# State-space mixer, then top-k attention with head mixing, over 32 sequences

A Trainium2 kernel in raw Bass, and a series of changes to it. Each change is traced through the code, then its result is given.

The kernel runs two phases in hand-synchronised engine streams, passing `x_mid` through DRAM between them. In the attention phase every engine walks `PERIODS`, which the Tensor and Vector streams divide into `BEATS`, with different sequences in the front, middle and back stages of one period. The Tensor engine forms queries, keys, scores, mixed heads and projections in eight PSUM banks named `FRONT`, `MIX`, `ATB` and `BACK`, and the Scalar and Vector engines move the results to SBUF. Scores are copied to `SN`, regrouped by DMA into `T8`, mixed across heads, masked, ranked and exponentiated, then mixed back and multiplied with `V`. Counting semaphores such as `s_made`, `s_kept`, `attended` and `ctx_gated` order each producer with its consumer and protect reused banks.

## The inputs

The reference program's inputs, by name, type and shape:

~~~text
L0_attn_x: float32 [32, 256, 128]
L0_attn_W_in: float32 [256, 128]
L0_attn_conv_w: float32 [128, 4]
L0_attn_conv_b: float32 [128]
L0_attn_W_dt: float32 [128, 128]
L0_attn_b_dt: float32 [128]
L0_attn_A_log: float32 [128, 16]
L0_attn_Bp: float32 [128, 16]
L0_attn_Cp: float32 [128, 16]
L0_attn_Dp: float32 [128]
L0_attn_W_out: float32 [128, 128]
L0_ffn_w1_w: float32 [512, 128]
L0_ffn_w1_s: float32 [512]
L0_ffn_w2_w: float32 [512, 128]
L0_ffn_w2_s: float32 [512]
L0_ffn_h1_w: float32 [512, 512]
L0_ffn_h1_s: float32 [512]
L0_ffn_h2_w: float32 [512, 512]
L0_ffn_h2_s: float32 [512]
L0_ffn_w3_w: float32 [128, 512]
L0_ffn_w3_s: float32 [128]
L1_attn_Wq: float32 [128, 1024]
L1_attn_Wk: float32 [128, 1024]
L1_attn_Wv: float32 [128, 1024]
L1_attn_W_pre_th: float32 [16, 16]
L1_attn_W_post_th: float32 [16, 16]
L1_attn_mem_k: float32 [16, 4, 64]
L1_attn_mem_v: float32 [16, 4, 64]
L1_attn_head_scale_params: float32 [1, 16, 1, 1]
L1_attn_Wg: float32 [128, 1024]
L1_attn_bg: float32 [1024]
L1_attn_Wo: float32 [1024, 128]
L1_ffn_w1_w: float32 [512, 128]
L1_ffn_w1_s: float32 [512]
L1_ffn_w2_w: float32 [512, 128]
L1_ffn_w2_s: float32 [512]
L1_ffn_h1_w: float32 [512, 512]
L1_ffn_h1_s: float32 [512]
L1_ffn_h2_w: float32 [512, 512]
L1_ffn_h2_s: float32 [512]
L1_ffn_w3_w: float32 [128, 512]
L1_ffn_w3_s: float32 [128]
~~~

## The kernel

This version passes the check below. Parts that the changes do not touch are left out, as marked.

~~~python
from contextlib import ExitStack
import numpy as np
import concourse.bass as bass
from concourse import mybir
F32 = mybir.dt.float32
ALU = mybir.AluOpType
ACT = mybir.ActivationFunctionType
AXIS = mybir.AxisListType
P = 128
SEQS, SEQ = 32, 256
STATES, TAPS = 16, 4
HID = 512
HC = HID // P
HEADS, DH, MEM, TOPK = 16, 64, 4, 64
INNER = HEADS * DH
IC = INNER // P
KEYS = MEM + SEQ
QG = P // HEADS
GROUPS = SEQ // QG
QUADS = GROUPS // 4
QK_SCALE = 10.0
LN_EPS = 1e-5
NORM_EPS = 1e-12
MASKED = float(np.finfo(np.float32).min)
HALF = GROUPS // 2
W_LO, W_HI = MEM + P, KEYS
EXP_LN, SILU, GELU = "natural_log_exp_and_others", "silu_and_others", "gelu_and_others"
def seen_by(group):
    return MEM + QG * (group + 1)
class Room:
    def __init__(self, nc, ctx):
        self.nc, self.ctx = nc, ctx
    def sem(self, name):
        return self.ctx.enter_context(self.nc.semaphore(name))
    def sems(self, name, n):
        return [self.sem(f"{name}{i}") for i in range(n)]
    def sb(self, name, shape):
        return self.ctx.enter_context(self.nc.sbuf_tensor(name, shape, F32))
    def sbs(self, name, shape, n):
        return [self.sb(f"{name}{i}", shape) for i in range(n)]
class Root:
    STEPS = 4
    def __init__(self, sems, name):
        self.logged = sems.sem(name + "_logged")
        self.guessed = sems.sem(name + "_guessed")
        self.stepped = sems.sem(name + "_stepped")
    def act_guess(self, act, k, v, y, t):
        act.activation(t, v, ACT.Ln).then_inc(self.logged, 1)
        act.wait_ge(self.logged, k + 1)
        act.activation(y, t, ACT.Exp, scale=-0.5).then_inc(self.guessed, 1)
    def pool_step(self, pool, k, v, y, t):
        pool.wait_ge(self.guessed, k + 1)
        pool.tensor_tensor(t, y, y, ALU.mult).then_inc(self.stepped, 1)
        pool.wait_ge(self.stepped, 4 * k + 1)
        pool.tensor_tensor(t, t, v, ALU.mult).then_inc(self.stepped, 1)
        pool.wait_ge(self.stepped, 4 * k + 2)
        pool.tensor_scalar(t, t, -0.5, 1.5, ALU.mult, ALU.add).then_inc(self.stepped, 1)
        pool.wait_ge(self.stepped, 4 * k + 3)
        pool.tensor_tensor(y, y, t, ALU.mult).then_inc(self.stepped, 1)
class Norm:
# ... lines 61 to 78 left out
    def pe_mean(self, pe, bank, r):
        pe.matmul(bank[:, 0:SEQ], self.meanmat[:], r, start=True, stop=True).then_inc(self.averaged, 1)
    def dve_centre(self, dve, k, bank, r):
        k += self.base
        dve.wait_ge(self.averaged, k + 1)
        dve.tensor_tensor(self.cen[:], r, bank[:, 0:SEQ], ALU.subtract).then_inc(self.centred, 1)
    def act_square(self, act, k):
        k += self.base
        act.wait_ge(self.centred, k + 1)
        act.activation(self.sq[:], self.cen[:], ACT.Square).then_inc(self.squared, 1)
    def pe_var(self, pe, k, bank):
        k += self.base
        pe.wait_ge(self.squared, k + 1)
        pe.matmul(bank[:, 0:1], self.sq[:, 0:P], self.meanmat[:, 0:1], start=True, stop=True)
        pe.matmul(bank[:, 1:2], self.sq[:, P:2 * P], self.meanmat[:, 0:1], start=True, stop=True).then_inc(self.varied, 1)
    def dve_lift(self, dve, k, bank):
        k += self.base
        dve.wait_ge(self.varied, k + 1)
        dve.tensor_scalar(self.var[:], bank[:, 0:2], LN_EPS, None, ALU.add).then_inc(self.lifted, 1)
    def act_root(self, act, k):
        k += self.base
        act.wait_ge(self.lifted, k + 1)
        self.root.act_guess(act, k, self.var[:], self.rs[:], self.t[:])
    def pool_root(self, pool, k):
        k += self.base
        self.root.pool_step(pool, k, self.var[:], self.rs[:], self.t[:])
    def pe_spread(self, pe, k, bank):
        k += self.base
        pe.wait_ge(self.root.stepped, Root.STEPS * (k + 1))
        for t in range(2):
            last = pe.matmul(bank[:, t * P:(t + 1) * P], self.rs[:, t:t + 1].to_broadcast([P, P]), self.ident[:],
                             start=True, stop=True)
        last.then_inc(self.spread, 1)
    def dve_finish(self, dve, k, bank, result):
        k += self.base
        dve.wait_ge(self.spread, k + 1)
        dve.tensor_tensor(result, self.cen[:], bank[:, 0:SEQ], ALU.mult).then_inc(self.normed, 1)
# ... lines 116 to 136 left out
    def weigh(self, room):
        shapes = {"w1": [P, HID], "w2": [P, HID], "h1": [P, HC, HID], "h2": [P, HC, HID], "w3": [P, HC, P],
                  "s": [P, 4 * HC + 1]}
        self.w = {k: room.sb(f"w_{self.name}{k}", shape) for k, shape in shapes.items()}
    def hidden(self, room):
        self.a, self.b = room.sb(f"{self.name}_a", [P, HC, SEQ]), room.sb(f"{self.name}_b", [P, HC, SEQ])
    def load(self, queue, d, sem):
        for k, t in self.w.items():
            queue.dma_start(t[:], d[self.name + k]).then_inc(sem, 16)
    def scale(self, k, m):
        return self.w["s"][:, k * HC + m:k * HC + m + 1]
    def pe_in(self, pe, layer, half, x, made):
        o = self.banks[layer][half]
        for m in range(2):
            c = (2 * half + m) * P
            last = pe.matmul(o[:, m * SEQ:(m + 1) * SEQ], self.w[layer][:, c:c + P], x, start=True, stop=True)
        last.then_inc(made, 1)
    def pe_w1(self, pe, half, x):
        self.pe_in(pe, "w1", half, x, self.w1_made)
    def act_silu(self, act, k, half):
        k += self.base
        act.wait_ge(self.w1_made, 2 * k + half + 1)
        o = self.banks["w1"][half]
        for m in range(2):
            mm = 2 * half + m
            last = act.activation(self.a[:, mm, :], o[:, m * SEQ:(m + 1) * SEQ], ACT.Silu, scale=self.scale(0, mm))
        last.then_inc(self.silu_made, 1)
    def pe_w2(self, pe, half, x):
        self.pe_in(pe, "w2", half, x, self.w2_made)
# ... lines 166 to 175 left out
    def pe_hidden(self, pe, layer, m, src, made, ready=None):
        o = self.banks[layer][m // 2]
        for c in range(HC):
            if ready and c % 2 == 0:
                pe.wait_ge(ready[0], ready[1] + c // 2 + 1)
            last = pe.matmul(o[:, (m % 2) * SEQ:(m % 2 + 1) * SEQ], self.w[layer][:, c, m * P:(m + 1) * P], src[:, c, :],
                             start=c == 0, stop=c == HC - 1)
        if m % 2:
            last.then_inc(made, 1)
    def pe_h1(self, pe, k, m):
        k += self.base
        self.pe_hidden(pe, "h1", m, self.a, self.h1_made, (self.gated, 2 * k) if m == 0 else None)
    def act_h1(self, act, k, half):
        k += self.base
        act.wait_ge(self.h1_made, 2 * k + half + 1)
        o = self.banks["h1"][half]
        for m in range(2):
            mm = 2 * half + m
            last = act.activation(self.b[:, mm, :], o[:, m * SEQ:(m + 1) * SEQ], ACT.Gelu, scale=self.scale(2, mm))
        last.then_inc(self.h1_kept, 1)
    def pe_h2(self, pe, k, m):
        k += self.base
        self.pe_hidden(pe, "h2", m, self.b, self.h2_made, (self.h1_kept, 2 * k) if m == 0 else None)
    def act_h2(self, act, k, half):
        k += self.base
        act.wait_ge(self.h2_made, 2 * k + half + 1)
        o = self.banks["h2"][half]
        for m in range(2):
            mm = 2 * half + m
            last = act.activation(self.a[:, mm, :], o[:, m * SEQ:(m + 1) * SEQ], ACT.Gelu, scale=self.scale(3, mm))
        last.then_inc(self.h2_kept, 1)
    def pe_w3(self, pe, k):
        k += self.base
        o = self.banks["w3"][0]
        for c in range(HC):
            if c % 2 == 0:
                pe.wait_ge(self.h2_kept, 2 * k + c // 2 + 1)
            last = pe.matmul(o[:, 0:SEQ], self.w["w3"][:, c, :], self.a[:, c, :], start=c == 0, stop=c == HC - 1)
        last.then_inc(self.w3_made, 1)
    def dve_add(self, dve, k, x, r):
        k += self.base
        dve.wait_ge(self.w3_made, k + 1)
        dve.scalar_tensor_tensor(out=r, in0=self.banks["w3"][0][:, 0:SEQ], scalar=self.w["s"][:, 4 * HC:4 * HC + 1], in1=x,
                                 op0=ALU.mult, op1=ALU.add).then_inc(self.added, 1)
class Shared:
    def __init__(self, nc, ctx, d):
        room = self.room = Room(nc, ctx)
        self.d = d
        self.bank = [ctx.enter_context(nc.psum_tensor(f"bank{i}", [P, 512], F32)) for i in range(8)]
        self.x_mid = nc.dram_tensor("x_mid", [P, SEQS * SEQ], F32).ap()
# ... lines 226 to 240 left out
    def load_block1(self, queue):
        parts = {"wq": self.wq, "wk": self.wk, "wv": self.wv, "wg": self.wg, "wo": self.wo, "esel": self.esel,
                 "mask": self.mask, "hv": self.hv, "mk": self.mk}
        for name, t in parts.items():
            queue.dma_start(t[:], self.d[name]).then_inc(self.weights1_in, 16)
        self.f1.load(queue, self.d, self.weights1_in)
    WEIGHTS1 = 16 * (9 + 6)
def mixer_phase(nc, sh, ctx):
# ... lines 249 to 261 left out
    NX, ND = 4, 8
# ... lines 263 to 281 left out
    YBANK, FBANK, OBANK, LBANK = bank[0:2], bank[5], bank[6], bank[7]
    ON_DVE = [s for s in range(STATES) if s % 3 == 2]
    ON_PE = [s for s in range(STATES) if s % 3 != 2]
    PARTS = 1 + len(ON_DVE)
    PERIODS = SEQS + 4
    def seq(b):
        return 0 <= b < SEQS
# ... lines 289 to 305 left out
    def tensor(pe):
# ... lines 307 to 313 left out
        def mix(b, s):
            pe.wait_ge(scanned, b * STATES + s + 1)
            if s == 0 and b >= 2:
                pe.wait_ge(z_made, b - 1)
            pe.matmul(YBANK[b % 2][:, 0:SEQ], mix_d[:, s, :], hs[(b * STATES + s) % ND][:], start=s == 0, stop=False).then_inc(summed, 1)
        def mix_end(b):
            pe.wait_ge(y_parted, PARTS * (b + 1))
            pe.matmul(YBANK[b % 2][:, 0:SEQ], ident[:], part_y[b % 2][:], start=False, stop=True).then_inc(y_made, 1)
        for p in range(PERIODS):
            f, s_, o, n, l = p, p - 1, p - 2, p - 3, p - 4
            for t in range(STATES):
# ... lines 325 to 335 left out
                if t == 1 and seq(f):
# ... lines 337 to 340 left out
                    for k in range(TAPS):
                        pe.matmul(FBANK[:, 0:SEQ], w_conv[:, k, :], x[:, 1 + k:1 + k + SEQ], start=k == 0, stop=k == TAPS - 1)
                    pe.matmul(FBANK[:, SEQ:2 * SEQ], w_res[:], x[:, 4:], start=True, stop=True).then_inc(conved, 1)
                if t == 2 and seq(n):
                    if n:
# ... lines 346 to 349 left out
                if t == 3 and seq(f):
                    pe.wait_ge(sres_made, f + 1)
                    pe.matmul(FBANK[:, 0:SEQ], w_dt[:], xc[f % 2][:], start=True, stop=True).then_inc(dt_made, 1)
                if t == 3 and seq(o):
                    pe.wait_ge(z_made, o + 1)
                    pe.matmul(OBANK[:, 0:SEQ], w_out[:], z[:], start=True, stop=True).then_inc(projected, 1)
                if t == 4 and seq(l):
                    nb.pe_var(pe, l, LBANK)
# ... lines 358 to 381 left out
        def decay(b, s):
            j = b * STATES + s
            if s == 0:
                act.wait_ge(delta_made, b + 1)
            if j >= ND:
                act.wait_ge(scanned, j - ND + 1)
            act.activation(dA[j % ND][:], delta[b % 2][:], ACT.Exp, scale=neg_a[:, s:s + 1]).then_inc(decayed, 1)
# ... lines 389 to 445 left out
    def vector(dve):
# ... lines 447 to 458 left out
        def scan(b, s):
            j = b * STATES + s
            if s == 0:
                dve.wait_ge(dx_made, b + 1)
            dve.wait_ge(decayed, j + 1)
            was = j - ND
            if was >= 0 and was % STATES in ON_PE:
                dve.wait_ge(summed, was // STATES * len(ON_PE) + ON_PE.index(was % STATES) + 1)
            dve.tensor_tensor_scan(hs[j % ND][:], dA[j % ND][:], dx[b % 2][:], 0.0, ALU.mult, ALU.add).then_inc(scanned, 1)
        def part(b, s):
            dve.wait_ge(scanned, b * STATES + s + 1)
            dve.wait_ge(y_parted, PARTS * b + 1 + ON_DVE.index(s))
            dve.scalar_tensor_tensor(out=part_y[b % 2][:], in0=hs[(b * STATES + s) % ND][:], scalar=bc[:, s:s + 1],
                                     in1=part_y[b % 2][:], op0=ALU.mult, op1=ALU.add).then_inc(y_parted, 1)
# ... lines 473 to 549 left out
def attention_phase(nc, sh, ctx, out):
# ... lines 551 to 553 left out
    f1.hidden(room)
    SLOT, PERIODS, KM = 8, SEQS + 2, HEADS * MEM
    BEATS = QUADS * SLOT
    pre, post = room.sb("pre", [P, P]), room.sb("post", [P, P])
    def width(g):
        return seen_by(g | 1)
    ROW = [sum(width(k) for k in range(g)) for g in range(GROUPS + 1)]
    T8 = room.sbs("T8_", [P, ROW[GROUPS]], 2)
    def scores(b, g, a=0, z=None):
        z = seen_by(g) if z is None else z
        return T8[b % 2][:, ROW[g] + a:ROW[g] + z]
    QUAD = [(30 - 2 * i, 31 - 2 * i, 2 * i, 2 * i + 1) for i in range(QUADS)]
    PREMIX = [list(range(HALF)), [g for i in range(QUADS) for g in (30 - 2 * i, 31 - 2 * i)]]
    PAIR_AT = {g: (blk * HALF + k) // 2 for blk in range(2) for k, g in enumerate(PREMIX[blk])}
    SN = room.sb("SN", [P, HEADS, KEYS])
    qz = room.sb("qz", [P, HEADS, SEQ])
    kT = room.sb("kT", [P, IC, KEYS])
    ktok = room.sb("ktok", [P, INNER])
    sq = room.sbs("sq", [P, 512], 2)
    qn = room.sb("qn", [HEADS, SEQ])
    q_sq, q_t, rq = (room.sb(n, [P, 2 * HEADS]) for n in ("q_sq", "q_t", "rq"))
    k_sq, k_t, rk = (room.sb(n, [P, HEADS]) for n in ("k_sq", "k_t", "rk"))
    V = room.sb("V", [P, 3, INNER])
    gate = room.sb("gate", [P, IC, SEQ])
    N1 = SEQ - (HALF - 1) * QG
    AT0, AT1 = room.sb("AT0", [P, HEADS, SEQ]), room.sb("AT1", [P, HEADS, N1])
    AT2 = room.sb("AT2", [MEM, HEADS, QG])
    NXB = 3
    xb = room.sbs("xb", [P, MEM + SEQ], NXB)
    E = room.sbs("E", [P, KEYS], 4)
    W = room.sbs("W", [P, KEYS], 2)
# ... lines 585 to 597 left out
    zeroed, pre_ready, mk_stage, memk_ready, wo_ready = (sems.sem(n) for n in
                                                         ("zeroed", "pre_ready", "mk_stage", "memk_ready", "wo_ready"))
    mk_root, q_root, k_root = Root(sems, "mk"), Root(sems, "q"), Root(sems, "k")
    q_made, q_squared, q_kept, q_summed = (sems.sem(n) for n in ("q_made", "q_squared", "q_kept", "q_summed"))
    qn_made, q_turned, q_clipped = (sems.sem(n) for n in ("qn_made", "q_turned", "q_clipped"))
    k_made, k_squared, k_reduced, k_clipped = (sems.sem(n) for n in ("k_made", "k_squared", "k_reduced", "k_clipped"))
    k_scaled, k_turned, k_kept = (sems.sem(n) for n in ("k_scaled", "k_turned", "k_kept"))
    s_made, s_kept = sems.sem("s_made"), sems.sem("s_kept")
    premixed, t_kept, masked = sems.sem("premixed"), sems.sem("t_kept"), sems.sem("masked")
    ranked, peaked, turned, e_made, shared = (sems.sem(n) for n in ("ranked", "peaked", "turned", "e_made", "shared"))
    posts_made, back_mixed, at_kept = sems.sem("posts_made"), sems.sem("back_mixed"), sems.sem("at_kept")
    v_made, v_kept, g_made, g_kept = (sems.sem(n) for n in ("v_made", "v_kept", "g_made", "g_kept"))
    attended, ctx_gated, wo_made, r2_made = (sems.sem(n) for n in ("attended", "ctx_gated", "wo_made", "r2_made"))
    KEPT = [sum(3 + (k in (0, QUADS - 1)) for k in range(i)) for i in range(QUADS + 1)]
    AT_KEEPS = KEPT[QUADS]
    S_PIECES = [[range(h, min(h + 3, HEADS)) for h in range(0, HEADS, 3)], [range(h, h + 1) for h in range(HEADS)]]
    S_BEFORE = (0, len(S_PIECES[0]))
    S_ALL = len(S_PIECES[0]) + len(S_PIECES[1])
    PREMIX_BEAT = [list(range(35, 51)), [51, 52, 53, 54, 54, 55, 56, 56, 57, 58, 58, 59, 60, 61, 62, 63]]
    FRONT, MIX, ATB, BACK = bank[0:3], bank[3], bank[4:6], bank[6:8]
    K_TURN, Q_SUMS, Q_TURN = FRONT[2], FRONT[2], FRONT[2]
    WV = [(t, f) for t in range(3) for f in range(2)]
    SIZE = (P, P, MEM)
    TURNED = [g for g in range(GROUPS) if seen_by(g) > TOPK and seen_by(g) - TOPK + 1 < TOPK]
    WHOLE = [g for g in range(GROUPS) if seen_by(g) <= TOPK]
    def seq(b):
        return 0 <= b < SEQS
    def sync(sp):
        for b in range(2):
            sp.wait_ge(sh.mid_out[b], 16 * (SEQS // 2))
        for s in sh.mixed_end:
            sp.wait_ge(s, 1)
        sp.wait_ge(zeroed, 1)
        for q in range(QG):
            s = slice(q * HEADS, (q + 1) * HEADS)
            sp.dma_start(pre[s, s], d["preT"]).then_inc(mixes_in, 16)
            sp.dma_start(post[s, s], d["postT"]).then_inc(mixes_in, 16)
        def regroup(b, blk):
            sp.wait_ge(s_kept, S_ALL * b + S_BEFORE[blk] + len(S_PIECES[blk]))
            if b >= 2 and blk == 0:
                sp.wait_ge(back_mixed, GROUPS * (b - 1))
            for k, g in enumerate(PREMIX[blk]):
                q = (g - blk * HALF) * QG
                sp.dma_start(scores(b, g), SN[q:q + QG, :, 0:seen_by(g)]).then_inc(regrouped[blk][k // 4], 16)
        sp.dma_start(xb[0][:, MEM:], sh.x_mid[:, 0:SEQ]).then_inc(x_loaded[0], 16)
        for p in range(PERIODS):
            f, r, a = p, p - 1, p - 2
            if seq(f + 1):
                b = f + 1
                if b >= NXB:
                    sp.wait_ge(r2_made, b - NXB + 1)
                sp.dma_start(xb[b % NXB][:, MEM:], sh.x_mid[:, b * SEQ:(b + 1) * SEQ]).then_inc(x_loaded[b % NXB], 16)
            if seq(f):
                regroup(f, 0)
# ... lines 652 to 655 left out
            if seq(r):
                sp.wait_ge(v_kept, len(WV) * r + 2)
                sp.dma_start(V[0:MEM, 0, :], d["mem_v"]).then_inc(memv_in, 16)
        for b in range(2):
            sp.wait_ge(y_out[b], 16 * (SEQS // 2))
    def tensor(pe):
# ... lines 662 to 669 left out
        def q_piece(b, c2):
            x = xb[b % NXB]
            o = FRONT[c2 % 2]
            if c2 >= 2:
                pe.wait_ge(q_kept, IC // 2 * b + c2 - 1)
            for c in range(2):
                at = (2 * c2 + c) * P
                last = pe.matmul(o[:, c * SEQ:(c + 1) * SEQ], sh.wq[:, at:at + P], x[:, MEM:], start=True, stop=True)
            last.then_inc(q_made, 1)
        def q_sum(b, c2):
# ... lines 680 to 682 left out
            for c in range(2):
                cc = 2 * c2 + c
                last = pe.matmul(Q_SUMS[0:HEADS, 0:SEQ], sh.esel[:, cc, :], sq[c2 % 2][:, c * SEQ:(c + 1) * SEQ],
                                 start=cc == 0, stop=cc == IC - 1)
            last.then_inc(q_summed, 1)
        def q_turn(b):
            pe.wait_ge(qn_made, b + 1)
            for t in range(2):
                last = pe.transpose(Q_TURN[:, t * HEADS:(t + 1) * HEADS], qn[:, t * P:(t + 1) * P], ident[0:HEADS, 0:HEADS])
            last.then_inc(q_turned, 1)
        def k_piece(b, t, f):
            x = xb[b % NXB]
            if t == 0 and f == 0:
                pe.wait_ge(x_loaded[b % NXB], 16 * (b // NXB + 1))
                if b:
                    pe.wait_ge(s_kept, S_ALL * b)
            if t:
                pe.wait_ge(k_scaled, 4 * b + f + 1)
            pe.matmul(FRONT[f][:], x[:, MEM + t * P:MEM + (t + 1) * P], sh.wk[:, f * 512:(f + 1) * 512],
                      start=True, stop=True).then_inc(k_made, 1)
        def k_turn(b, t, c4):
            pe.wait_ge(k_scaled, 4 * b + 2 * t + c4 + 1)
            if t or c4:
                pe.wait_ge(k_kept, 4 * b + 2 * t + c4)
            for c in range(4):
                at = (4 * c4 + c) * P
                last = pe.transpose(K_TURN[:, c * P:(c + 1) * P], ktok[:, at:at + P], ident[:])
            last.then_inc(k_turned, 1)
        def score(b, blk, piece):
            n = S_BEFORE[blk] + piece
            o = FRONT[n % 3]
            if n == 0:
                pe.wait_ge(q_clipped, b + 1)
                pe.wait_ge(q_kept, IC // 2 * (b + 1))
                if b:
                    pe.wait_ge(g_kept, IC // 2 * b)
            if n >= 3:
                pe.wait_ge(s_kept, S_ALL * b + n - 2)
            w = W_LO if blk == 0 else W_HI
            for j, h in enumerate(S_PIECES[blk][piece]):
                last = pe.matmul(o[:, j * w:(j + 1) * w], qz[:, h, blk * P:(blk + 1) * P], kT[:, h // 2, 0:w],
                                 start=True, stop=True)
            last.then_inc(s_made, 1)
        def premix(b, blk, k):
            g = PREMIX[blk][k]
            n = GROUPS * b + HALF * blk + k
            if k % 4 == 0:
                pe.wait_ge(regrouped[blk][k // 4], 64 * (b + 1))
            if n:
                pe.wait_ge(t_kept, n)
            pe.matmul(MIX[:, 0:seen_by(g)], pre[:], scores(b, g), start=True, stop=True).then_inc(premixed, 1)
        def mix_back(b, i, j):
            g = QUAD[i][j]
            n = GROUPS * b + 4 * i + j
            at0, at1 = ATB
            pe.wait_ge(posts_made, n + 1)
            if j == 0 and n:
                pe.wait_ge(at_kept, AT_KEEPS * b + KEPT[i])
            m = min(width(g), P)
            last = pe.matmul(at0[0:m, j * P:(j + 1) * P], scores(b, g, 0, m), posts[j][:], start=True, stop=True)
            if g >= HALF:
                m = min(width(g), 2 * P) - P
                last = pe.matmul(at1[0:m, j * P:(j + 1) * P], scores(b, g, P, P + m), posts[j][:], start=True, stop=True)
            if g in (HALF - 1, GROUPS - 1):
                c = P if g == HALF - 1 else 2 * P
                last = pe.matmul(at1[0:MEM, 2 * P:3 * P], scores(b, g, c, c + MEM), posts[j][:], start=True, stop=True)
            last.then_inc(back_mixed, 1)
        def attend(b, c2):
            o = BACK[c2 % 2]
            if c2 == 0:
                pe.wait_ge(at_kept, AT_KEEPS * (b + 1))
                pe.wait_ge(memv_in, 16 * (b + 1))
                pe.wait_ge(v_kept, len(WV) * (b + 1))
            if c2 >= 2:
                pe.wait_ge(ctx_gated, IC // 2 * b + c2 - 1)
            for c in range(2):
                for half in range(2):
                    h = 2 * (2 * c2 + c) + half
                    out_ = o[half * DH:(half + 1) * DH, c * SEQ:(c + 1) * SEQ]
                    cols = slice(h * DH, (h + 1) * DH)
                    pe.matmul(out_, V[:, 0, cols], AT0[:, h, :], start=True, stop=False)
                    pe.matmul(out_[:, SEQ - N1:SEQ], V[:, 1, cols], AT1[:, h, :], start=False, stop=False)
                    last = pe.matmul(out_[:, SEQ - QG:SEQ], V[0:MEM, 2, cols], AT2[:, h, :], start=False, stop=True)
            last.then_inc(attended, 1)
        def project_out(b):
            for c in range(IC):
                if c in (0, IC - 2):
                    pe.wait_ge(ctx_gated, IC // 2 * b + (3 if c == 0 else 4))
                last = pe.matmul(BACK[0][:, 0:SEQ], sh.wo[:, c, :], gate[:, c, :], start=c == 0, stop=c == IC - 1)
            last.then_inc(wo_made, 1)
        def v_piece(b, n):
            t, f = WV[n]
            if n >= 2:
                pe.wait_ge(v_kept, len(WV) * b + n - 1)
            pe.matmul(BACK[n % 2][0:SIZE[t], :], xb[b % NXB][:, t * P:t * P + SIZE[t]], sh.wv[:, f * 512:(f + 1) * 512],
                      start=True, stop=True).then_inc(v_made, 1)
        def g_piece(b, c2):
            o = FRONT[c2 % 2]
            if c2 < 2 and seq(b + 1):
                pe.wait_ge(q_kept, IC // 2 * (b + 1) + c2 + 3)
            if c2 >= 2:
                pe.wait_ge(g_kept, IC // 2 * b + c2 - 1)
            for c in range(2):
                at = (2 * c2 + c) * P
                last = pe.matmul(o[:, c * SEQ:(c + 1) * SEQ], sh.wg[:, at:at + P], xb[b % NXB][:, MEM:], start=True, stop=True)
            last.then_inc(g_made, 1)
        for p in range(PERIODS):
            f, r, a = p, p - 1, p - 2
            for t in range(BEATS):
# ... lines 792 to 814 left out
                if t == 16 and seq(a):
                    pe.wait_ge(r2_made, a + 1)
                    nc_.pe_mean(pe, BACK[1], r2[:])
                if t == 18 and seq(a):
                    nc_.pe_var(pe, a, BACK[1])
                if t == 21 and seq(a):
                    nc_.pe_spread(pe, a, BACK[1])
                if t in (22, 24, 25) and seq(r):
                    for c2 in ((0, 1) if t == 22 else (t - 22,)):
                        g_piece(r, c2)
                if t == 23 and seq(a):
                    pe.wait_ge(nc_.normed, nc_.base + a + 1)
                    f1.pe_w1(pe, 0, x_c[:])
                    f1.pe_w1(pe, 1, x_c[:])
                if t == 24 and seq(f):
                    q_turn(f)
                if t == 25 and seq(a):
                    for half in range(2):
                        pe.wait_ge(f1.silu_made, 2 * (f1.base + a) + half + 1)
                        f1.pe_w2(pe, half, x_c[:])
                if 28 <= t < 32 and seq(a):
                    f1.pe_h1(pe, a, t - 28)
                if 27 <= t < 33 and seq(f):
                    score(f, 0, t - 27)
                if 35 <= t < 39 and seq(a):
                    f1.pe_h2(pe, a, t - 35)
                if t == 41 and seq(a):
                    f1.pe_w3(pe, a)
                if 40 <= t < 48 and seq(f):
                    score(f, 1, 2 * (t - 40))
                    score(f, 1, 2 * (t - 40) + 1)
                if t == 43 and seq(a):
                    pe.wait_ge(f1.added, f1.base + a + 1)
                    nd.pe_mean(pe, BACK[1], r3[:])
                if t == 45 and seq(a):
                    nd.pe_var(pe, a, BACK[1])
                if t == 48 and seq(a):
                    nd.pe_spread(pe, a, BACK[1])
                if t in (50, 51, 53, 54, 56, 57) and seq(r):
                    n = (50, 51, 53, 54, 56, 57).index(t)
                    if n == 0 and seq(a):
                        pe.wait_ge(nd.normed, nd.base + a + 1)
                    v_piece(r, n)
                for blk in range(2):
                    for k in range(HALF):
                        if PREMIX_BEAT[blk][k] == t and seq(f):
                            premix(f, blk, k)
    def scalar(act):
# ... lines 863 to 865 left out
        act.preload_act_table_set(EXP_LN)
        act.activation(sq[0][0:KM, 0:DH], sh.mk[:, 0:DH], ACT.Square).then_inc(mk_stage, 1)
        act.wait_ge(mk_stage, 3)
        mk_root.act_guess(act, 0, mkv[:, 1:2], mkv[:, 3:4], mkv[:, 2:3])
        act.wait_ge(zeroed, 2)
        act.wait_ge(wo_ready, 1)
        def exps(b, i):
            k = QUADS * b + i
            act.wait_ge(peaked, k + 1)
            for j, g in enumerate(QUAD[i]):
                n = seen_by(g)
                if g in WHOLE:
                    act.activation(scores(b, g), scores(b, g), ACT.Exp, bias=peak[k % 2][:, j:j + 1],
                                   accum_out=total[k % 2][:, j:j + 1]).then_inc(e_made, 1)
                else:
                    act.activation(E[j][:, 0:n], scores(b, g), ACT.Exp, bias=peak[k % 2][:, j:j + 1]).then_inc(e_made, 1)
        def k_square(b, t, f):
            act.wait_ge(k_made, 4 * b + 2 * t + f + 1)
            act.activation(sq[f][:], FRONT[f][:], ACT.Square).then_inc(k_squared, 1)
        def k_guess(b, t):
            act.wait_ge(k_clipped, 2 * b + t + 1)
            k_root.act_guess(act, 2 * b + t, k_sq[:], rk[:], k_t[:])
        def k_keep(b, t, c4):
            act.wait_ge(k_turned, 4 * b + 2 * t + c4 + 1)
            act.activation(kT[:, 4 * c4:4 * c4 + 4, MEM + t * P:MEM + (t + 1) * P],
                           K_TURN[:].rearrange("p (c t) -> p c t", c=4), ACT.Copy).then_inc(k_kept, 1)
        def q_keep(b, c2):
            o = FRONT[c2 % 2]
            act.wait_ge(q_made, IC // 2 * b + c2 + 1)
            if c2 >= 2:
                act.wait_ge(q_summed, IC // 2 * b + c2 - 1)
            act.activation(sq[c2 % 2][:], o[:], ACT.Square).then_inc(q_squared, 1)
            for half in range(2):
                rows = slice(half * DH, (half + 1) * DH)
                dst = qz[rows, 4 * c2:4 * c2 + 4, :].rearrange("p (c two) t -> p c two t", two=2)[:, :, half, :]
                last = act.activation(dst, o[rows, :].rearrange("p (c t) -> p c t", c=2), ACT.Copy)
            last.then_inc(q_kept, 1)
        def qn_keep(b):
            act.wait_ge(q_summed, IC // 2 * (b + 1))
            act.activation(qn[:], Q_SUMS[0:HEADS, 0:SEQ], ACT.Copy).then_inc(qn_made, 1)
        def q_guess(b):
            act.wait_ge(q_clipped, b + 1)
            q_root.act_guess(act, b, q_sq[:], rq[:], q_t[:])
        def s_keep(b, blk, piece):
            n = S_BEFORE[blk] + piece
            act.wait_ge(s_made, S_ALL * b + n + 1)
            if n == 0:
                act.wait_ge(q_root.stepped, Root.STEPS * (b + 1))
            if blk == 1 and piece == 0:
                for sent in regrouped[0]:
                    act.wait_ge(sent, 64 * (b + 1))
            w = W_LO if blk == 0 else W_HI
            for j, h in enumerate(S_PIECES[blk][piece]):
                c = blk * HEADS + h
                last = act.activation(SN[:, h, 0:w], FRONT[n % 3][:, j * w:(j + 1) * w], ACT.Copy, scale=rq[:, c:c + 1])
            last.then_inc(s_kept, 1)
        def t_keep(b, blk, k):
            g = PREMIX[blk][k]
            act.wait_ge(premixed, GROUPS * b + HALF * blk + k + 1)
            act.activation(scores(b, g), MIX[:, 0:seen_by(g)], ACT.Copy).then_inc(t_kept, 1)
        def at_keep(b, i):
            at0, at1 = ATB
            big, small = QUAD[i][0], QUAD[i][2]
            act.wait_ge(back_mixed, GROUPS * b + 4 * (i + 1))
            if i == 0 and b:
                act.wait_ge(attended, IC // 2 * b)
            turn = lambda x: x.rearrange("p (q h) -> p h q", h=HEADS)
            q0, two = big * QG, 2 * QG
            act.activation(AT0[:, :, q0:q0 + two], turn(at0[:, 0:2 * P]), ACT.Copy).then_inc(at_kept, 1)
            m = width(small) if width(small) < P else P
            act.activation(AT0[0:m, :, small * QG:small * QG + two], turn(at0[0:m, 2 * P:4 * P]), ACT.Copy).then_inc(at_kept, 1)
            m, q1 = min(width(big), 2 * P) - P, q0 - (HALF - 1) * QG
            act.activation(AT1[0:m, :, q1:q1 + two], turn(at1[0:m, 0:2 * P]), ACT.Copy).then_inc(at_kept, 1)
            if i == 0:
                act.activation(AT2[:], turn(at1[0:MEM, 2 * P:3 * P]), ACT.Copy).then_inc(at_kept, 1)
            if i == QUADS - 1:
                act.activation(AT1[0:MEM, :, 0:QG], turn(at1[0:MEM, 2 * P:3 * P]), ACT.Copy).then_inc(at_kept, 1)
        def v_keep(b, n):
            t, f = WV[n]
            act.wait_ge(v_made, len(WV) * b + n + 1)
            act.activation(V[0:SIZE[t], t, f * 512:(f + 1) * 512], BACK[n % 2][0:SIZE[t], :], ACT.Copy).then_inc(v_kept, 1)
        def g_keep(b, c2):
            act.wait_ge(g_made, IC // 2 * b + c2 + 1)
            for c in range(2):
                cc = 2 * c2 + c
                last = act.activation(gate[:, cc, :], FRONT[c2 % 2][:, c * SEQ:(c + 1) * SEQ], ACT.Tanh,
                                      bias=hh[:, IC + cc:IC + cc + 1], scale=0.5)
            last.then_inc(g_kept, 1)
# ... lines 954 to 1031 left out
    def vector(dve):
# ... lines 1033 to 1035 left out
        dve.wait_ge(mk_stage, 1)
        dve.tensor_reduce(mkv[:, 0:1], sq[0][0:KM, 0:DH], AXIS.X, ALU.add).then_inc(mk_stage, 1)
        dve.wait_ge(mk_stage, 2)
        dve.tensor_scalar(mkv[:, 1:2], mkv[:, 0:1], NORM_EPS ** 2, None, ALU.max).then_inc(mk_stage, 1)
# ... lines 1040 to 1042 left out
        for half in range(2):
            rows = slice(half * DH, (half + 1) * DH)
            src = bank[0][rows, 0:KM].rearrange("p (c two m) -> p c two m", two=2, m=MEM)[:, :, half, :]
            dve.tensor_copy(kT[rows, :, 0:MEM], src).then_inc(memk_ready, 1)
        dve.tensor_scalar(hh[:], sh.hv[:], 0.5, None, ALU.mult).then_inc(mk_stage, 1)
        dve.wait_ge(mk_stage, 6)
        for c in range(IC):
            last = dve.tensor_scalar(sh.wo[:, c, :], sh.wo[:, c, :], hh[:, c:c + 1], None, ALU.mult)
        last.then_inc(wo_ready, 1)
        dve.wait_ge(mixes_in, 16 * 2 * QG)
        dve.tensor_scalar(pre[:], pre[:], QK_SCALE, None, ALU.mult).then_inc(pre_ready, 1)
        count = 0
        def share_out(k):
            dve.wait_ge(ranked, count)
            dve.wait_ge(e_made, 4 * (k + 1))
            if k >= 2:
                dve.wait_ge(posts_made, 4 * (k - 1))
            dve.reciprocal(share[k % 2][:], total[k % 2][:]).then_inc(shared, 1)
# ... lines 1061 to 1122 left out
        def rank_steps(i):
            n = 5
            for g in QUAD[i]:
                if g not in WHOLE:
                    below = seen_by(g) - TOPK + 1
                    n += (2 + 2 * ((below - 1) // 8)) if below < TOPK else (1 + 2 * ((TOPK - 1) // 8))
            return n
        def k_reduce(b, t, f):
            dve.wait_ge(k_squared, 4 * b + 2 * t + f + 1)
            dve.tensor_reduce(k_sq[:, f * 8:(f + 1) * 8], sq[f][:].rearrange("p (h d) -> p h d", d=DH), AXIS.X,
                              ALU.add).then_inc(k_reduced, 1)
        def k_scale(b, t, f):
            if f == 0:
                dve.wait_ge(k_root.stepped, Root.STEPS * (2 * b + t + 1))
                if b or t:
                    dve.wait_ge(k_turned, 4 * b + 2 * t)
            by_head = lambda x: x.rearrange("p (h d) -> p h d", d=DH)
            dve.tensor_tensor(by_head(ktok[:, f * 512:(f + 1) * 512]), by_head(FRONT[f][:]),
                              rk[:, f * 8:(f + 1) * 8].unsqueeze(2).to_broadcast([P, 8, DH]), ALU.mult).then_inc(k_scaled, 1)
        def gate_ctx(b, c2):
            dve.wait_ge(attended, IC // 2 * b + c2 + 1)
            if c2 == 0:
                dve.wait_ge(g_kept, IC // 2 * (b + 1))
            view = gate[:, 2 * c2:2 * c2 + 2, :].rearrange("p c t -> p (c t)")
            dve.scalar_tensor_tensor(out=view, in0=view, scalar=1.0, in1=BACK[c2 % 2][:], op0=ALU.add,
                                     op1=ALU.mult).then_inc(ctx_gated, 1)
        for p in range(PERIODS):
            f, r, a = p, p - 1, p - 2
            for t in range(BEATS):
# ... lines 1152 to 1170 left out
                if t == 15 and seq(a):
                    dve.wait_ge(wo_made, a + 1)
                    dve.tensor_tensor(r2[:], BACK[0][:, 0:SEQ], xb[a % NXB][:, MEM:], ALU.add).then_inc(r2_made, 1)
                if t == 17 and seq(a):
                    nc_.dve_centre(dve, a, BACK[1], r2[:])
                if t == 19 and seq(a):
                    nc_.dve_lift(dve, a, BACK[1])
                if t == 22 and seq(a):
                    nc_.dve_finish(dve, a, BACK[1], x_c[:])
                if t == 25 and seq(f):
                    dve.wait_ge(q_turned, f + 1)
                    dve.tensor_scalar(q_sq[:], Q_TURN[:, 0:2 * HEADS], NORM_EPS ** 2, None, ALU.max).then_inc(q_clipped, 1)
                if t in (26, 27) and seq(a):
                    f1.dve_gate(dve, a, t - 26)
                if t == 42 and seq(a):
                    f1.dve_add(dve, a, x_c[:], r3[:])
                if t == 44 and seq(a):
                    nd.dve_centre(dve, a, BACK[1], r3[:])
                if t == 46 and seq(a):
                    nd.dve_lift(dve, a, BACK[1])
                if t == 49 and seq(a):
                    if a >= 2:
                        dve.wait_ge(y_out[a % 2], 16 * (a // 2))
                    nd.dve_finish(dve, a, BACK[1], x_d[a % 2][:])
            if r == SEQS - 1:
                share_out(QUADS * SEQS - 1)
    def gpsimd(pool):
        for s in sh.mixed_end:
            pool.wait_ge(s, 1)
        for b in range(2):
            pool.wait_ge(sh.mid_out[b], 16 * (SEQS // 2))
        pool.memset(pre[:], 0.0)
        pool.memset(post[:], 0.0).then_inc(zeroed, 1)
        for x in (*T8, AT0, AT1, AT2, qz):
            pool.memset(x[:], 0.0) if x in T8 else pool.memset(x[:].rearrange("p h t -> p (h t)"), 0.0)
        for x in xb:
            last = pool.memset(x[:, 0:MEM], 0.0)
        last.then_inc(zeroed, 1)
        mk_root.pool_step(pool, 0, mkv[:, 1:2], mkv[:, 3:4], mkv[:, 2:3])
        pool.wait_ge(mixes_in, 16 * 2 * QG)
        def share_posts(k):
            pool.wait_ge(shared, k + 1)
            if k:
                pool.wait_ge(back_mixed, 4 * k)
            for j in range(4):
                pool.tensor_scalar(posts[j][:], post[:], share[k % 2][:, j:j + 1], 1.0, ALU.mult, ALU.mult).then_inc(posts_made, 1)
        def turn(b, i):
            for g in QUAD[i][2:]:
                if g in TURNED:
                    pool.wait_ge(masked, HALF * b + PAIR_AT[g] + 1)
                    pool.tensor_scalar(neg[g % 2][:, 0:seen_by(g)], scores(b, g), -1.0, 1.0, ALU.mult, ALU.mult).then_inc(turned, 1)
        def hide(b, blk, k):
            g = PREMIX[blk][k]
            pool.wait_ge(t_kept, GROUPS * b + HALF * blk + k + 2)
            at = ROW[g] + seen_by(g) - QG
            apart = ROW[g + 1] + seen_by(g + 1) - QG - at
            for one in range(2):
                at1 = at + one * apart
                last = pool.tensor_tensor(T8[b % 2][:, at1:at1 + QG], T8[b % 2][:, at1:at1 + QG], sh.mask[:], ALU.add)
            last.then_inc(masked, 1)
        for p in range(PERIODS):
# ... lines 1232 to 1261 left out
def program(nc, d, out):
    with ExitStack() as ctx:
        sh = Shared(nc, ctx, d)
        with ExitStack() as inner:
            mixer_phase(nc, sh, inner)
        with ExitStack() as inner:
            attention_phase(nc, sh, inner, out)
def lay_out(i):
    a = {}
    as_is = lambda x: np.ascontiguousarray(np.asarray(x))
    a["xT"] = as_is(np.asarray(i["L0_attn_x"]).reshape(SEQS * SEQ, P).T)
    w_in = np.asarray(i["L0_attn_W_in"])
    a["w_in"], a["w_resT"] = as_is(w_in[:P]), as_is(w_in[P:].T)
    a["w_dtT"], a["w_outT"] = as_is(np.asarray(i["L0_attn_W_dt"]).T), as_is(np.asarray(i["L0_attn_W_out"]).T)
    col = lambda n: np.asarray(i[n]).reshape(-1, 1)
    a["vec"] = np.concatenate([np.asarray(i["L0_attn_conv_w"]), col("L0_attn_conv_b"), col("L0_attn_b_dt"), col("L0_attn_Dp")], 1)
    a["ssm"] = np.concatenate([np.asarray(i[f"L0_attn_{n}"]) for n in ("A_log", "Bp", "Cp")], 1)
# ... lines 1279 to 1306 left out
def kernel(**inputs):
# ... lines 1308 to 1311 left out
    d = {n: nc.dram_tensor("in_" + n, a.shape, mybir.dt.from_np(a.dtype), kind="ExternalInput").ap()
         for n, a in arrays.items()}
    out = nc.dram_tensor("out_y", [P, SEQS * SEQ], F32, kind="ExternalOutput").ap()
# ... lines 1315 to 1319 left out
~~~

## The check

Each version is built for the chip and then run in the instruction-level simulator with its race detector on. The run must end, and the outputs must be finite and agree with the reference within bounds. A version can fail by a data race (a PSUM bank conflict among them), a semaphore race, a deadlock, NaN or inf, wrong values, a read of memory that it has not written, or a refusal by the build. The simulator fills memory that was never written with NaN and refuses most reads of bytes that still belong to an earlier tile.

## Change 1, to the kernel above

~~~diff
--- before.py
+++ after.py
@@ -566,7 +566,7 @@
     PREMIX = [list(range(HALF)), [g for i in range(QUADS) for g in (30 - 2 * i, 31 - 2 * i)]]
     PAIR_AT = {g: (blk * HALF + k) // 2 for blk in range(2) for k, g in enumerate(PREMIX[blk])}
     SN = room.sb("SN", [P, HEADS, KEYS])
-    qz = room.sb("qz", [P, HEADS, SEQ])
+    qT = room.sb("qT", [P, IC, SEQ])
     kT = room.sb("kT", [P, IC, KEYS])
     ktok = room.sb("ktok", [P, INNER])
     sq = room.sbs("sq", [P, 512], 2)
@@ -610,7 +610,8 @@
     attended, ctx_gated, wo_made, r2_made = (sems.sem(n) for n in ("attended", "ctx_gated", "wo_made", "r2_made"))
     KEPT = [sum(3 + (k in (0, QUADS - 1)) for k in range(i)) for i in range(QUADS + 1)]
     AT_KEEPS = KEPT[QUADS]
-    S_PIECES = [[range(h, min(h + 3, HEADS)) for h in range(0, HEADS, 3)], [range(h, h + 1) for h in range(HEADS)]]
+    S_PIECES = [[range(h + half, min(h + 6, HEADS), 2) for h in range(0, HEADS, 6) for half in range(2)],
+                [range(h, h + 1) for h in range(HEADS)]]
     S_BEFORE = (0, len(S_PIECES[0]))
     S_ALL = len(S_PIECES[0]) + len(S_PIECES[1])
     PREMIX_BEAT = [list(range(35, 51)), [51, 52, 53, 54, 54, 55, 56, 56, 57, 58, 58, 59, 60, 61, 62, 63]]
@@ -710,19 +711,21 @@
             last.then_inc(k_turned, 1)
         def score(b, blk, piece):
             n = S_BEFORE[blk] + piece
-            o = FRONT[n % 3]
             if n == 0:
                 pe.wait_ge(q_clipped, b + 1)
                 pe.wait_ge(q_kept, IC // 2 * (b + 1))
                 if b:
                     pe.wait_ge(g_kept, IC // 2 * b)
-            if n >= 3:
-                pe.wait_ge(s_kept, S_ALL * b + n - 2)
+            if n >= 2:
+                pe.wait_ge(s_kept, S_ALL * b + n - 1)
             w = W_LO if blk == 0 else W_HI
-            for j, h in enumerate(S_PIECES[blk][piece]):
-                last = pe.matmul(o[:, j * w:(j + 1) * w], qz[:, h, blk * P:(blk + 1) * P], kT[:, h // 2, 0:w],
-                                 start=True, stop=True)
-            last.then_inc(s_made, 1)
+            for j, even in enumerate(S_PIECES[blk][piece]):
+                for half in range(2):
+                    rows = slice(half * DH, (half + 1) * DH)
+                    last = pe.matmul(FRONT[(n + half) % 3][:, j * w:(j + 1) * w], qT[rows, even // 2, blk * P:(blk + 1) * P],
+                                     kT[rows, even // 2, 0:w], start=True, stop=True)
+                    if j == len(S_PIECES[blk][piece]) - 1:
+                        last.then_inc(s_made, 1)
         def premix(b, blk, k):
             g = PREMIX[blk][k]
             n = GROUPS * b + HALF * blk + k
@@ -748,7 +751,7 @@
                 last = pe.matmul(at1[0:MEM, 2 * P:3 * P], scores(b, g, c, c + MEM), posts[j][:], start=True, stop=True)
             last.then_inc(back_mixed, 1)
         def attend(b, c2):
-            o = BACK[c2 % 2]
+            o, cols = BACK[c2 % 2], lambda h: slice(h * DH, (h + 1) * DH)
             if c2 == 0:
                 pe.wait_ge(at_kept, AT_KEEPS * (b + 1))
                 pe.wait_ge(memv_in, 16 * (b + 1))
@@ -834,7 +837,7 @@
                         f1.pe_w2(pe, half, x_c[:])
                 if 28 <= t < 32 and seq(a):
                     f1.pe_h1(pe, a, t - 28)
-                if 27 <= t < 33 and seq(f):
+                if t in (27, 29, 31) and seq(f):
                     score(f, 0, t - 27)
                 if 35 <= t < 39 and seq(a):
                     f1.pe_h2(pe, a, t - 35)
@@ -842,7 +845,6 @@
                     f1.pe_w3(pe, a)
                 if 40 <= t < 48 and seq(f):
                     score(f, 1, 2 * (t - 40))
-                    score(f, 1, 2 * (t - 40) + 1)
                 if t == 43 and seq(a):
                     pe.wait_ge(f1.added, f1.base + a + 1)
                     nd.pe_mean(pe, BACK[1], r3[:])
@@ -895,11 +897,7 @@
             if c2 >= 2:
                 act.wait_ge(q_summed, IC // 2 * b + c2 - 1)
             act.activation(sq[c2 % 2][:], o[:], ACT.Square).then_inc(q_squared, 1)
-            for half in range(2):
-                rows = slice(half * DH, (half + 1) * DH)
-                dst = qz[rows, 4 * c2:4 * c2 + 4, :].rearrange("p (c two) t -> p c two t", two=2)[:, :, half, :]
-                last = act.activation(dst, o[rows, :].rearrange("p (c t) -> p c t", c=2), ACT.Copy)
-            last.then_inc(q_kept, 1)
+            act.activation(qT[:, 2 * c2:2 * c2 + 2, :], o[:].rearrange("p (c t) -> p c t", c=2), ACT.Copy).then_inc(q_kept, 1)
         def qn_keep(b):
             act.wait_ge(q_summed, IC // 2 * (b + 1))
             act.activation(qn[:], Q_SUMS[0:HEADS, 0:SEQ], ACT.Copy).then_inc(qn_made, 1)
@@ -1201,7 +1199,7 @@
             pool.wait_ge(sh.mid_out[b], 16 * (SEQS // 2))
         pool.memset(pre[:], 0.0)
         pool.memset(post[:], 0.0).then_inc(zeroed, 1)
-        for x in (*T8, AT0, AT1, AT2, qz):
+        for x in (*T8, AT0, AT1, AT2):
             pool.memset(x[:], 0.0) if x in T8 else pool.memset(x[:].rearrange("p h t -> p (h t)"), 0.0)
         for x in xb:
             last = pool.memset(x[:, 0:MEM], 0.0)
~~~

The change replaces the zero-padded `qz` with a packed `qT`, and makes each `score` call compute an even and an odd head piece from 64-row halves into two `FRONT` banks. Two things are to be checked: whether the `s_kept` wait in `score` covers the last reads of both banks it writes, and whether `s_keep` finds each head of `S_PIECES` in the bank and columns where `score` put it.

A call of `score` with `n` writes from rows 0 to 63 into `FRONT[n % 3]` and from rows 64 to 127 into `FRONT[(n + 1) % 3]`. From `n` = 4 on, those banks last held pieces n - 3 and n - 2; at `n` = 2 they are `FRONT[2]`, which no piece of this sequence has used yet, and `FRONT[0]` with piece 0. `pe.wait_ge(s_kept, S_ALL * b + n - 1)` asks for pieces 0 to n - 2, so both have been read. `s_keep` itself waits on `s_made`, so the earlier write from the other row half is also complete. At `n == 0`, `q_clipped` covers the read of `FRONT[2]`, and `q_kept` with `g_kept` covers `FRONT[0]` and `FRONT[1]`.

Block 0 pieces begin 0, 2, 4 and 1, 3, 5. Called with piece 0, `even // 2` selects chunks 0, 1, 2, so heads 0, 2, 4 land in `FRONT[0]` and 1, 3, 5 in `FRONT[1]`, at columns `j * w`. `s_keep` reads pieces 0 and 1 exactly there. In block 1 head 2i and head 2i + 1 land in consecutive banks. Three calls and eight calls raise `s_made` 6 + 16 = 22 times, which equals `S_ALL`.

Verdict: it passes the check.

Result: the version passed the check.

## Change 2, on top of change 1

~~~diff
--- before.py
+++ after.py
@@ -759,13 +759,13 @@
             if c2 >= 2:
                 pe.wait_ge(ctx_gated, IC // 2 * b + c2 - 1)
             for c in range(2):
-                for half in range(2):
-                    h = 2 * (2 * c2 + c) + half
-                    out_ = o[half * DH:(half + 1) * DH, c * SEQ:(c + 1) * SEQ]
-                    cols = slice(h * DH, (h + 1) * DH)
-                    pe.matmul(out_, V[:, 0, cols], AT0[:, h, :], start=True, stop=False)
-                    pe.matmul(out_[:, SEQ - N1:SEQ], V[:, 1, cols], AT1[:, h, :], start=False, stop=False)
-                    last = pe.matmul(out_[:, SEQ - QG:SEQ], V[0:MEM, 2, cols], AT2[:, h, :], start=False, stop=True)
+                tiles = [(o[half * DH:(half + 1) * DH, c * SEQ:(c + 1) * SEQ], 2 * (2 * c2 + c) + half) for half in range(2)]
+                for out_, h in tiles:
+                    pe.matmul(out_, V[:, 0, cols(h)], AT0[:, h, :], start=True, stop=False)
+                for out_, h in tiles:
+                    pe.matmul(out_[:, SEQ - N1:SEQ], V[:, 1, cols(h)], AT1[:, h, :], start=False, stop=False)
+                for out_, h in tiles:
+                    last = pe.matmul(out_[:, SEQ - QG:SEQ], V[0:MEM, 2, cols(h)], AT2[:, h, :], start=False, stop=True)
             last.then_inc(attended, 1)
         def project_out(b):
             for c in range(IC):
@@ -845,6 +845,7 @@
                     f1.pe_w3(pe, a)
                 if 40 <= t < 48 and seq(f):
                     score(f, 1, 2 * (t - 40))
+                    score(f, 1, 2 * (t - 40) + 1)
                 if t == 43 and seq(a):
                     pe.wait_ge(f1.added, f1.base + a + 1)
                     nd.pe_mean(pe, BACK[1], r3[:])
~~~

The change reorders `attend` so both heads' matmuls alternate at each accumulation step, and adds a second `score` call per beat for block 1. Two things are to be checked: whether the block 1 `score` calls produce each piece once, in the bank and `s_made` order `s_keep` expects, and whether each half's `start=True` in `attend` leaves the other half's open sum in `o` intact.

At `t` = 40 the Tensor engine now calls `score` for block 1 with piece 0 and then piece 1, so `n` is 6 and then 7. The call with 6 writes head 0 from rows 0 to 63 into `FRONT[0]` and head 1 from rows 64 to 127 into `FRONT[1]`. The call with 7 has the single head 1, and `even // 2` is 0. Its half 0 reads rows 0 to 63 and writes `FRONT[7 % 3]`, which is `FRONT[1]`. Its wait is `s_kept` for n - 1 = 6 pieces, which are the block 0 pieces 0 to 5. Nothing makes it wait for piece 7, just written there from the other row half. Row tiles run concurrently, so two writes meet in all four quadrants of one bank.

The calls also raise `s_made` 32 times for 16 pieces and put head 0 where head 1 is expected, but the collision comes on the first such pair.

In `attend` the halves occupy partitions 0 to 63 and 64 to 127. A `start=True` clears bits only in the quadrants it writes, so the other half's sum stays intact.

Verdict: it fails with a data race.

Result: the version failed with a data race.

~~~text
PsumBankConflict: PSUM bank conflict (core 0): PE WRITE(bank1) and the earlier PE WRITE(bank1) both use PSUM bank 1, partitions 0-31, and nothing orders them: the earlier instruction is PE instruction #2402 and engine PE is only synchronized with PE instructions through #2399. PSUM collision: two Tensor Engine matmuls from different row tiles (stationary operands at SBUF partitions 64 and 0, tiling mode 64x128) write the same PSUM bank quadrant (partitions 0-127 and 0-127) without ordering. The PE array runs different row tiles of one tiling mode concurrently; on trn2 this is NRT error 1004 (PSUM_COLLISION) at 4 or more fp32 columns per matmul and silently wrong sums at 1-2 columns. Order the two with a semaphore wait, or put them on different banks. (neuron-cc's scheduler fences such pairs, in a pass concourse does not run; Tile serializes the accesses to each PSUM bank.)
[cut]
~~~

## Change 3, on top of change 1

~~~diff
--- before.py
+++ after.py
@@ -759,13 +759,13 @@
             if c2 >= 2:
                 pe.wait_ge(ctx_gated, IC // 2 * b + c2 - 1)
             for c in range(2):
-                for half in range(2):
-                    h = 2 * (2 * c2 + c) + half
-                    out_ = o[half * DH:(half + 1) * DH, c * SEQ:(c + 1) * SEQ]
-                    cols = slice(h * DH, (h + 1) * DH)
-                    pe.matmul(out_, V[:, 0, cols], AT0[:, h, :], start=True, stop=False)
-                    pe.matmul(out_[:, SEQ - N1:SEQ], V[:, 1, cols], AT1[:, h, :], start=False, stop=False)
-                    last = pe.matmul(out_[:, SEQ - QG:SEQ], V[0:MEM, 2, cols], AT2[:, h, :], start=False, stop=True)
+                tiles = [(o[half * DH:(half + 1) * DH, c * SEQ:(c + 1) * SEQ], 2 * (2 * c2 + c) + half) for half in range(2)]
+                for out_, h in tiles:
+                    pe.matmul(out_, V[:, 0, cols(h)], AT0[:, h, :], start=True, stop=False)
+                for out_, h in tiles:
+                    pe.matmul(out_[:, SEQ - N1:SEQ], V[:, 1, cols(h)], AT1[:, h, :], start=False, stop=False)
+                for out_, h in tiles:
+                    last = pe.matmul(out_[:, SEQ - QG:SEQ], V[0:MEM, 2, cols(h)], AT2[:, h, :], start=False, stop=True)
             last.then_inc(attended, 1)
         def project_out(b):
             for c in range(IC):
~~~

The change reorders `attend` so that the two heads of a pair alternate at each of the three accumulation steps instead of running one after the other. Two things are to be checked: whether a `start=True` matmul on one half of `o` leaves the other half's open accumulation intact, and whether the matmul that raises `attended` is issued after all others of that `c2`.

`tiles` pairs `o[0:64]` with the even head and `o[64:128]` with the odd head, both at columns `c * SEQ` to `(c + 1) * SEQ` of one bank. The Trainium skill's page "PSUM — Partial Sum Buffer" gives the region cleared by a starting matmul as the whole bank, but only on the 32-partition quadrants it writes. Half 0 owns quadrants 0 and 1, half 1 owns 2 and 3, so neither `start=True` touches the other's bits. For `c` = 1 the clear does reach the columns of `c` = 0, yet all six matmuls of `c` = 0 stand earlier, and matmuls complete in program order. The later steps add on columns 120 to 255 and 248 to 255, inside the 256 that the first step wrote.

`last` is assigned only in the third inner loop, and `last.then_inc(attended, 1)` stands after the `c` loop. It therefore belongs to the twelfth matmul, `c` = 1 and half 1. Since matmuls finish in order, the value that `gate_ctx` awaits, `IC // 2 * b + c2 + 1`, follows all twelve.

Verdict: it passes the check.

Result: the version passed the check.

## Change 4, to the kernel above

~~~diff
--- before.py
+++ after.py
@@ -610,7 +610,8 @@
     attended, ctx_gated, wo_made, r2_made = (sems.sem(n) for n in ("attended", "ctx_gated", "wo_made", "r2_made"))
     KEPT = [sum(3 + (k in (0, QUADS - 1)) for k in range(i)) for i in range(QUADS + 1)]
     AT_KEEPS = KEPT[QUADS]
-    S_PIECES = [[range(h, min(h + 3, HEADS)) for h in range(0, HEADS, 3)], [range(h, h + 1) for h in range(HEADS)]]
+    S_PIECES = [[range(h + half, min(h + 6, HEADS), 2) for h in range(0, HEADS, 6) for half in range(2)],
+                [range(h, h + 1) for h in range(HEADS)]]
     S_BEFORE = (0, len(S_PIECES[0]))
     S_ALL = len(S_PIECES[0]) + len(S_PIECES[1])
     PREMIX_BEAT = [list(range(35, 51)), [51, 52, 53, 54, 54, 55, 56, 56, 57, 58, 58, 59, 60, 61, 62, 63]]
~~~

The change regroups block 0 of `S_PIECES` from runs of three consecutive heads into pieces of even or odd heads, leaving `score` and `s_keep` as they are. Two things are to be checked: whether `score` and `s_keep` agree on the head held by each column range of `FRONT`, and whether the new pieces cover every head once with `S_BEFORE` and `S_ALL` still matching the calls.

`score` and `s_keep` both run `for j, h in enumerate(S_PIECES[blk][piece]):`. The first writes columns `j * w` to `(j + 1) * w` of `FRONT[n % 3]` from `qz[:, h, ...]` and `kT[:, h // 2, 0:w]`. The second reads the same columns of the same bank into `SN[:, h, 0:w]` with the scale of column `blk * HEADS + h`. For piece 1 the heads become 1, 3, 5, and both sides take them in that order. `qz` holds one padded plane per head, so a head's product does not depend on its neighbours in the piece. With `W_LO` = 132, three heads need 396 of the 512 columns.

The starts 0, 6, 12 with two parities give 0, 2, 4; 1, 3, 5; 6, 8, 10; 7, 9, 11; 12, 14; 13, 15, which is every head once. That is six pieces, so `S_BEFORE` is (0, 6) and `S_ALL` is 22. Beats 27 to 32 call pieces 0 to 5, one `s_made` each. Each piece still fills one bank, and the wait for n - 2 kept pieces covers piece n - 3, its former holder.

Verdict: it passes the check.

Result: the version passed the check.

## Change 5, on top of change 3

~~~diff
--- before.py
+++ after.py
@@ -610,8 +610,7 @@
     attended, ctx_gated, wo_made, r2_made = (sems.sem(n) for n in ("attended", "ctx_gated", "wo_made", "r2_made"))
     KEPT = [sum(3 + (k in (0, QUADS - 1)) for k in range(i)) for i in range(QUADS + 1)]
     AT_KEEPS = KEPT[QUADS]
-    S_PIECES = [[range(h + half, min(h + 6, HEADS), 2) for h in range(0, HEADS, 6) for half in range(2)],
-                [range(h, h + 1) for h in range(HEADS)]]
+    S_PIECES = [[range(h, min(h + 3, HEADS)) for h in range(0, HEADS, 3)], [range(h, h + 1) for h in range(HEADS)]]
     S_BEFORE = (0, len(S_PIECES[0]))
     S_ALL = len(S_PIECES[0]) + len(S_PIECES[1])
     PREMIX_BEAT = [list(range(35, 51)), [51, 52, 53, 54, 54, 55, 56, 56, 57, 58, 58, 59, 60, 61, 62, 63]]
~~~

The change returns block 0 of `S_PIECES` to runs of three consecutive heads, while `score` keeps computing two pieces per call from `qT` halves. Two things are to be checked: whether the heads `score` derives from `even // 2` and `half` are those `s_keep` reads from the same `FRONT` columns, and whether every head's block 0 scores reach `SN`.

Block 0 pieces are now 0, 1, 2; 3, 4, 5; 6, 7, 8; 9, 10, 11; 12, 13, 14; and 15. `score` runs with pieces 0, 2 and 4. For piece 0, `even // 2` gives chunks 0, 0, 1, so `FRONT[0]` receives heads 0, 0, 2 and `FRONT[1]` receives heads 1, 1, 3. `s_keep` takes `FRONT[0]` as heads 0, 1, 2 and `FRONT[1]` as heads 3, 4, 5. Head 1 thus gets the scores of head 0, and heads 3, 4, 5 get those of 1, 1, 3.

Piece 2 computes 6, 6, 8 and 7, 7, 9, which are stored as 6, 7, 8 and 9, 10, 11. Piece 4 computes 12, 12, 14 and 13, 13, 15; the first three are stored as 12, 13, 14 and the first `w` columns of the others as 15. Heads 4, 5, 10 and 11 are not computed for block 0, and there only 0, 2, 6, 8, 12, 14 are right. Every slot of `SN` is still written and `s_made` still rises six times, so no count or bank rule is broken. Ten of sixteen heads carry another head's scores for the first 128 queries, so the output is wrong.

Verdict: it gives wrong values.

Result: the version gave wrong values.

~~~text
output 0 (32, 256, 128): relative error 1.016e-01 (under 2e-2 is asked for); farthest at (14, 0, 96): 0.5962568521499634 for -1.6586413383483887
~~~

## Change 6, to the kernel above

~~~diff
--- before.py
+++ after.py
@@ -766,8 +766,8 @@
             last.then_inc(attended, 1)
         def project_out(b):
             for c in range(IC):
-                if c in (0, IC - 2):
-                    pe.wait_ge(ctx_gated, IC // 2 * b + (3 if c == 0 else 4))
+                if c % 2 == 0:
+                    pe.wait_ge(ctx_gated, IC // 2 * b + c // 2 + 1)
                 last = pe.matmul(BACK[0][:, 0:SEQ], sh.wo[:, c, :], gate[:, c, :], start=c == 0, stop=c == IC - 1)
             last.then_inc(wo_made, 1)
         def v_piece(b, n):
~~~

The change makes `project_out` wait on `ctx_gated` before every second chunk, for one more gated piece each time, instead of for three pieces at the start and four near the end. Two things are to be checked: whether `gate_ctx` has finished reading `BACK[0]` before the first matmul of `project_out` writes it, and whether each `gate[:, c, :]` is gated before its matmul reads it.

`gate_ctx` reads `BACK[c2 % 2]`, so `BACK[0]` is read for `c2` = 0 and again for `c2` = 2, the read that raises `ctx_gated` to 4b + 3. The first matmul of `project_out` writes `BACK[0][:, 0:SEQ]`. Its wait at `c` = 0 is now `IC // 2 * b + c // 2 + 1`, which is 4b + 1, met once the read for `c2` = 0 is done. The strongest earlier wait in `attend`, for `c2` = 3, asks for 4b + 2. So the Vector engine can still be reading `BACK[0]` for `c2` = 2 while the Tensor engine overwrites it. The Trainium skill's page "PSUM — Partial Sum Buffer" forbids two engines on one bank and quadrant together, and here both span all 128 partitions. Columns 0 to 255 of that attended sum can also be lost before they are gated.

The `gate` chunks are covered: `gate_ctx` with `c2` writes chunks `2 * c2` and `2 * c2 + 1`, and the waits at `c` = 0, 2, 4, 6 ask for 1, 2, 3, 4 gated pieces. The operand is ready; the bank it is summed into is not free.

Verdict: it fails with a data race.

Result: the version failed with a data race.

~~~text
PsumBankConflict: PSUM bank conflict (core 0): PE WRITE(bank6) and the earlier DVE READ(bank6) both use PSUM bank 6, partitions 0-31, and nothing orders them: the earlier instruction is DVE instruction #1805 and engine PE is only synchronized with DVE instructions through #1795. Two engines may not access one 2048-byte PSUM bank within the same 32-partition quadrant at the same time, reads included and whether or not their bytes overlap (here partitions 0-127 on DVE and 0-127 on PE): the bank is one single-ported RAM per partition and the hardware does not arbitrate. On trn2 the NEFF runs to completion and NRT reports TRAINIUM_NC_ERROR_TYPE_PSUM_COLLISION (NRT_EXEC_COMPLETED_WITH_ERR, code 1004), a colliding read can return corrupted data and a colliding Activation or DVE write is mostly dropped; measured for every pairing of a PE write, an Activation read or write and a DVE read or write in one block, clean across quadrants and across banks. Order the two with a semaphore wait, or put them on different banks. (neuron-cc's scheduler fences such pairs, in a pass concourse does not run; Tile serializes the accesses to each PSUM bank.)
[cut]
~~~
